# Query norm folded into the softmax scale, projection merged over both token tiles, and Newton steps moved to GpSimd

A Trainium2 kernel in Tile, reviewed for correctness before it was run.

## The reference

~~~python
import numpy as np
import jax
import jax.numpy as jnp
def _softmax(x, axis=-1):
    return jax.nn.softmax(x, axis=axis)
def _gelu(x):
    return jax.nn.gelu(x, approximate=True)
def _silu(x):
    return jax.nn.silu(x)
def _sigmoid(x):
    return jax.nn.sigmoid(x)
def _layernorm(x, axis=-1, eps=1e-05):
    m = jnp.mean(x, axis=axis, keepdims=True)
    v = jnp.var(x, axis=axis, keepdims=True)
    return (x - m) / jnp.sqrt(v + eps)
def _scatter_add(tgt, idx, src, axis=0):
    return tgt.at[idx].add(src)
def _segment_sum(src, seg, n):
    return jax.ops.segment_sum(src, seg, n)
kernel_name = 'mk_flamingo_gated_d1_seqx_r8_77eb4d'
def setup_inputs(seed: int=0):
    np.random.seed(seed)
    _w = jnp.asarray
    def _rec_inputs():
        import jax
        import jax.numpy as jnp
        _rk = jax.random.key(seed)
        x = 7.22e-05 + 1 * jax.random.normal(jax.random.fold_in(_rk, 1), (8, 256, 128), jnp.float32)
        _lenS = 256 - jax.random.randint(jax.random.fold_in(_rk, 7), (8,), 0, max(1, 256 // 4) + 1, jnp.int32)
        _lenS2 = 256 - jax.random.randint(jax.random.fold_in(_rk, 8), (8,), 0, max(1, 256 // 4) + 1, jnp.int32)
        _ctx_1024P = jax.random.normal(jax.random.fold_in(_rk, 11), (8, 16, 128), jnp.float32)
        _ctx_1024c = jax.random.dirichlet(jax.random.fold_in(_rk, 511), 0.3 * jnp.ones((16,), jnp.float32), (8, 256))
        _ctx_1024t = jnp.einsum('bsk,bkd->bsd', _ctx_1024c, _ctx_1024P)
        _ctx_1024t = _ctx_1024t * jax.lax.rsqrt(jnp.mean(jnp.square(_ctx_1024t)) + 1e-12) * 0.953939
        ctx_1024 = 4.13588e-05 + 0.999923 * (_ctx_1024t + 0.3 * jax.random.normal(jax.random.fold_in(_rk, 611), (8, 256, 128), jnp.float32))
        _g = jax.random.normal(jax.random.fold_in(_rk, 9001), (2, 1), jnp.float32)
        _g = jnp.sign(_g) * jnp.maximum(jnp.abs(_g), 1.0) + (_g == 0) * 1.0
        g_xattn = _g[0]
        g_ffn = _g[1]
        return (x, ctx_1024, g_xattn, g_ffn)
    x, ctx_1024, g_xattn, g_ffn = _rec_inputs()
    def _L0_xattn_setup():
        import jax, jax.numpy as jnp
        import numpy as np
        H = 16
        D_MODEL = 128
        D_K = D_MODEL // H
        def _split_heads(x, B, T):
            return x.reshape(B, T, H, D_K).transpose(0, 2, 1, 3)
        key = jax.random.key(seed)
        ks = jax.random.split(key, 11)
        B, T = (4, 256)
        s = 1.0 / np.sqrt(D_MODEL)
        inp = {'query': jax.random.normal(ks[0], (B, T, D_MODEL), jnp.float32), 'key': jax.random.normal(ks[1], (B, T, D_MODEL), jnp.float32), 'value': jax.random.normal(ks[2], (B, T, D_MODEL), jnp.float32), 'Wq': jax.random.normal(ks[3], (D_MODEL, D_MODEL), jnp.float32) * s, 'bq': jnp.zeros((D_MODEL,), jnp.float32), 'Wk': jax.random.normal(ks[4], (D_MODEL, D_MODEL), jnp.float32) * s, 'bk': jnp.zeros((D_MODEL,), jnp.float32), 'Wv': jax.random.normal(ks[5], (D_MODEL, D_MODEL), jnp.float32) * s, 'bv': jnp.zeros((D_MODEL,), jnp.float32), 'Wo': jax.random.normal(ks[6], (D_MODEL, D_MODEL), jnp.float32) * s, 'bo': jnp.zeros((D_MODEL,), jnp.float32)}
        return inp
    _L0_xattn_all = _L0_xattn_setup()
    _L0_xattn_in = {k: v for k, v in _L0_xattn_all.items() if k in ('Wq', 'bq', 'Wk', 'bk', 'Wv', 'bv', 'Wo', 'bo')}
    del _L0_xattn_all
    def _L0_ffn_setup():
        import jax, jax.numpy as jnp
        import numpy as np
        DIM = 128
        DEPTH = 6
        HEADS = 16
        DIM_HEAD = 64
        WINDOW = 32
        INNER = HEADS * DIM_HEAD
        DIM_INNER = int(DIM * 4 * 2 / 3)
        QK_SCALE = 8.0
        def shift_tokens(t):
            a, s = jnp.split(t, 2, -1)
            s = jnp.pad(s, ((0, 0), (1, 0), (0, 0)))[:, :-1]
            return jnp.concatenate([a, s], -1)
        def l2norm(t):
            return t / jnp.maximum(jnp.linalg.norm(t, axis=-1, keepdims=True), 1e-12)
        def rotate_half(x):
            x1, x2 = jnp.split(x, 2, -1)
            return jnp.concatenate([-x2, x1], -1)
        def rotary_tables(n):
            half = jnp.arange(0, DIM_HEAD, 2, dtype=jnp.float32)
            inv_freq = 1.0 / 10000.0 ** (half / DIM_HEAD)
            t = jnp.arange(n, dtype=jnp.float32)
            freqs = t[:, None] * inv_freq[None, :]
            freqs = jnp.concatenate([freqs, freqs], -1)
            base_scale = (half + 0.4 * DIM_HEAD) / (1.4 * DIM_HEAD)
            power = (t - n // 2) / (WINDOW // 2)
            scale = base_scale[None, :] ** power[:, None]
            scale = jnp.concatenate([scale, scale], -1)
            return (freqs, scale)
        def local_attention(q, k, v):
            b, h, n, d = q.shape
            w = WINDOW
            nw = n // w
            bq = q.reshape(b, h, nw, w, d)
            bk = k.reshape(b, h, nw, w, d)
            bv = v.reshape(b, h, nw, w, d)
            def look(t):
                p = jnp.pad(t, ((0, 0), (0, 0), (1, 0), (0, 0), (0, 0)))
                return jnp.concatenate([p[:, :, :nw], p[:, :, 1:]], axis=3)
            bk2, bv2 = (look(bk), look(bv))
            seq = jnp.arange(n).reshape(nw, w)
            seq_p = jnp.pad(seq, ((1, 0), (0, 0)), constant_values=-1)
            jt = jnp.concatenate([seq_p[:nw], seq_p[1:]], axis=1)
            it = seq[:, :, None]
            jb = jt[:, None, :]
            mask = (it < jb) | (it > jb + w) | (jb == -1)
            sim = jnp.einsum('bhwie,bhwje->bhwij', bq, bk2) * QK_SCALE
            sim = jnp.where(mask, -jnp.finfo(sim.dtype).max, sim)
            attn = jax.nn.softmax(sim, -1)
            out = jnp.einsum('bhwij,bhwje->bhwie', attn, bv2)
            return out.reshape(b, h, n, d)
        def attn_layer(x, Wqkv, qs, ksc, Wo):
            b, n, _ = x.shape
            qkv = x @ Wqkv
            q, k, v = jnp.split(qkv, 3, -1)
            sh = lambda t: t.reshape(b, n, HEADS, DIM_HEAD).transpose(0, 2, 1, 3)
            q, k, v = (sh(q), sh(k), sh(v))
            q = l2norm(q) * qs
            k = l2norm(k) * ksc
            freqs, scale = rotary_tables(n)
            cos, sin = (jnp.cos(freqs), jnp.sin(freqs))
            q = q * cos * scale + rotate_half(q) * sin * scale
            inv = 1.0 / scale
            k = k * cos * inv + rotate_half(k) * sin * inv
            out = local_attention(q, k, v)
            out = out.transpose(0, 2, 1, 3).reshape(b, n, INNER)
            return out @ Wo
        def ffn_layer(x, g, bln, W1, b1, W2, b2):
            mu = x.mean(-1, keepdims=True)
            var = ((x - mu) ** 2).mean(-1, keepdims=True)
            xn = (x - mu) / jnp.sqrt(var + 1e-05) * g + bln
            hg = xn @ W1 + b1
            a, gate = jnp.split(hg, 2, -1)
            return a * jax.nn.gelu(gate, approximate=False) @ W2 + b2
        key = jax.random.key(seed)
        ks = jax.random.split(key, 8)
        B, N = (2, 256)
        init = lambda k, shape: jax.random.normal(k, shape, jnp.float32) * 0.02
        return {'x': jax.random.normal(ks[0], (B, N, DIM), jnp.float32), 'Wqkv': init(ks[1], (DEPTH, DIM, 3 * INNER)), 'q_scale': jnp.ones((DEPTH, DIM_HEAD), jnp.float32), 'k_scale': jnp.ones((DEPTH, DIM_HEAD), jnp.float32), 'Wo': init(ks[2], (DEPTH, INNER, DIM)), 'ln_g': jnp.ones((DEPTH, DIM), jnp.float32), 'ln_b': jnp.zeros((DEPTH, DIM), jnp.float32), 'W1': init(ks[3], (DEPTH, DIM, 2 * DIM_INNER)), 'b1': jnp.zeros((DEPTH, 2 * DIM_INNER), jnp.float32), 'W2': init(ks[4], (DEPTH, DIM_INNER, DIM)), 'b2': jnp.zeros((DEPTH, DIM), jnp.float32)}
    _L0_ffn_all = _L0_ffn_setup()
    _L0_ffn_in = {k: v for k, v in _L0_ffn_all.items() if k in ('Wqkv', 'q_scale', 'k_scale', 'Wo', 'ln_g', 'ln_b', 'W1', 'b1', 'W2', 'b2')}
    del _L0_ffn_all
    return {'x': x, 'ctx_1024': ctx_1024, 'g_xattn': g_xattn, 'g_ffn': g_ffn, 'L0_xattn_Wq': _L0_xattn_in['Wq'], 'L0_xattn_bq': _L0_xattn_in['bq'], 'L0_xattn_Wk': _L0_xattn_in['Wk'], 'L0_xattn_bk': _L0_xattn_in['bk'], 'L0_xattn_Wv': _L0_xattn_in['Wv'], 'L0_xattn_bv': _L0_xattn_in['bv'], 'L0_xattn_Wo': _L0_xattn_in['Wo'], 'L0_xattn_bo': _L0_xattn_in['bo'], 'L0_ffn_Wqkv': _L0_ffn_in['Wqkv'], 'L0_ffn_q_scale': _L0_ffn_in['q_scale'], 'L0_ffn_k_scale': _L0_ffn_in['k_scale'], 'L0_ffn_Wo': _L0_ffn_in['Wo'], 'L0_ffn_ln_g': _L0_ffn_in['ln_g'], 'L0_ffn_ln_b': _L0_ffn_in['ln_b'], 'L0_ffn_W1': _L0_ffn_in['W1'], 'L0_ffn_b1': _L0_ffn_in['b1'], 'L0_ffn_W2': _L0_ffn_in['W2'], 'L0_ffn_b2': _L0_ffn_in['b2']}
def reference(x, ctx_1024, g_xattn, g_ffn, L0_xattn_Wq, L0_xattn_bq, L0_xattn_Wk, L0_xattn_bk, L0_xattn_Wv, L0_xattn_bv, L0_xattn_Wo, L0_xattn_bo, L0_ffn_Wqkv, L0_ffn_q_scale, L0_ffn_k_scale, L0_ffn_Wo, L0_ffn_ln_g, L0_ffn_ln_b, L0_ffn_W1, L0_ffn_b1, L0_ffn_W2, L0_ffn_b2):
    import jax
    import jax.numpy as jnp
    def _L0_xattn_ref(query, key, value, Wq, bq, Wk, bk, Wv, bv, Wo, bo):
        import jax, jax.numpy as jnp
        import numpy as np
        H = 16
        D_MODEL = 128
        D_K = D_MODEL // H
        def _split_heads(x, B, T):
            return x.reshape(B, T, H, D_K).transpose(0, 2, 1, 3)
        B, T, _ = query.shape
        q = _split_heads(query @ Wq.T + bq, B, T)
        k = _split_heads(key @ Wk.T + bk, B, key.shape[1])
        v = _split_heads(value @ Wv.T + bv, B, value.shape[1])
        scores = jnp.einsum('bhqd,bhkd->bhqk', q, k) / jnp.sqrt(jnp.float32(D_K)).astype(q.dtype)
        weights = jax.nn.softmax(scores, axis=-1)
        x = jnp.einsum('bhqk,bhkd->bhqd', weights, v)
        x = x.transpose(0, 2, 1, 3).reshape(B, T, H * D_K)
        return x @ Wo.T + bo
    def _L0_ffn_ref(x, Wqkv, q_scale, k_scale, Wo, ln_g, ln_b, W1, b1, W2, b2):
        import jax, jax.numpy as jnp
        import numpy as np
        DIM = 128
        DEPTH = 6
        HEADS = 16
        DIM_HEAD = 64
        WINDOW = 32
        INNER = HEADS * DIM_HEAD
        DIM_INNER = int(DIM * 4 * 2 / 3)
        QK_SCALE = 8.0
        def shift_tokens(t):
            a, s = jnp.split(t, 2, -1)
            s = jnp.pad(s, ((0, 0), (1, 0), (0, 0)))[:, :-1]
            return jnp.concatenate([a, s], -1)
        def l2norm(t):
            return t / jnp.maximum(jnp.linalg.norm(t, axis=-1, keepdims=True), 1e-12)
        def rotate_half(x):
            x1, x2 = jnp.split(x, 2, -1)
            return jnp.concatenate([-x2, x1], -1)
        def rotary_tables(n):
            half = jnp.arange(0, DIM_HEAD, 2, dtype=jnp.float32)
            inv_freq = 1.0 / 10000.0 ** (half / DIM_HEAD)
            t = jnp.arange(n, dtype=jnp.float32)
            freqs = t[:, None] * inv_freq[None, :]
            freqs = jnp.concatenate([freqs, freqs], -1)
            base_scale = (half + 0.4 * DIM_HEAD) / (1.4 * DIM_HEAD)
            power = (t - n // 2) / (WINDOW // 2)
            scale = base_scale[None, :] ** power[:, None]
            scale = jnp.concatenate([scale, scale], -1)
            return (freqs, scale)
        def local_attention(q, k, v):
            b, h, n, d = q.shape
            w = WINDOW
            nw = n // w
            bq = q.reshape(b, h, nw, w, d)
            bk = k.reshape(b, h, nw, w, d)
            bv = v.reshape(b, h, nw, w, d)
            def look(t):
                p = jnp.pad(t, ((0, 0), (0, 0), (1, 0), (0, 0), (0, 0)))
                return jnp.concatenate([p[:, :, :nw], p[:, :, 1:]], axis=3)
            bk2, bv2 = (look(bk), look(bv))
            seq = jnp.arange(n).reshape(nw, w)
            seq_p = jnp.pad(seq, ((1, 0), (0, 0)), constant_values=-1)
            jt = jnp.concatenate([seq_p[:nw], seq_p[1:]], axis=1)
            it = seq[:, :, None]
            jb = jt[:, None, :]
            mask = (it < jb) | (it > jb + w) | (jb == -1)
            sim = jnp.einsum('bhwie,bhwje->bhwij', bq, bk2) * QK_SCALE
            sim = jnp.where(mask, -jnp.finfo(sim.dtype).max, sim)
            attn = jax.nn.softmax(sim, -1)
            out = jnp.einsum('bhwij,bhwje->bhwie', attn, bv2)
            return out.reshape(b, h, n, d)
        def attn_layer(x, Wqkv, qs, ksc, Wo):
            b, n, _ = x.shape
            qkv = x @ Wqkv
            q, k, v = jnp.split(qkv, 3, -1)
            sh = lambda t: t.reshape(b, n, HEADS, DIM_HEAD).transpose(0, 2, 1, 3)
            q, k, v = (sh(q), sh(k), sh(v))
            q = l2norm(q) * qs
            k = l2norm(k) * ksc
            freqs, scale = rotary_tables(n)
            cos, sin = (jnp.cos(freqs), jnp.sin(freqs))
            q = q * cos * scale + rotate_half(q) * sin * scale
            inv = 1.0 / scale
            k = k * cos * inv + rotate_half(k) * sin * inv
            out = local_attention(q, k, v)
            out = out.transpose(0, 2, 1, 3).reshape(b, n, INNER)
            return out @ Wo
        def ffn_layer(x, g, bln, W1, b1, W2, b2):
            mu = x.mean(-1, keepdims=True)
            var = ((x - mu) ** 2).mean(-1, keepdims=True)
            xn = (x - mu) / jnp.sqrt(var + 1e-05) * g + bln
            hg = xn @ W1 + b1
            a, gate = jnp.split(hg, 2, -1)
            return a * jax.nn.gelu(gate, approximate=False) @ W2 + b2
        for i in range(DEPTH):
            x = attn_layer(shift_tokens(x), Wqkv[i], q_scale[i], k_scale[i], Wo[i]) + x
            x = ffn_layer(shift_tokens(x), ln_g[i], ln_b[i], W1[i], b1[i], W2[i], b2[i]) + x
        return x
    x = x + jnp.tanh(g_xattn[0]) * _L0_xattn_ref(_layernorm(x, axis=-1), ctx_1024, ctx_1024, L0_xattn_Wq, L0_xattn_bq, L0_xattn_Wk, L0_xattn_bk, L0_xattn_Wv, L0_xattn_bv, L0_xattn_Wo, L0_xattn_bo)
    x = x + jnp.tanh(g_ffn[0]) * _L0_ffn_ref(_layernorm(x, axis=-1), L0_ffn_Wqkv, L0_ffn_q_scale, L0_ffn_k_scale, L0_ffn_Wo, L0_ffn_ln_g, L0_ffn_ln_b, L0_ffn_W1, L0_ffn_b1, L0_ffn_W2, L0_ffn_b2)
    return x
_drawn_inputs = setup_inputs
def setup_inputs(seed=0):
    import zlib
    import numpy as np
    out = dict(_drawn_inputs(seed))
    spreads = {'L0_xattn_bq': (0.0, 0.449),
     'L0_xattn_bk': (0.0, 0.8),
     'L0_xattn_bv': (0.0, 0.1),
     'L0_xattn_bo': (0.0, 0.1),
     'L0_ffn_q_scale': (1.0, 0.2),
     'L0_ffn_k_scale': (1.0, 0.2),
     'L0_ffn_ln_g': (1.0, 0.6),
     'L0_ffn_ln_b': (0.0, 0.745),
     'L0_ffn_b1': (0.0, 0.1),
     'L0_ffn_b2': (0.0, 0.1)}
    factors = {}
    for name, (base, spread) in spreads.items():
        noise = np.random.default_rng([zlib.crc32(name.encode()), seed]).standard_normal(out[name].shape)
        drawn = base * np.exp(spread * noise) if base else spread * noise
        out[name] = jnp.asarray(drawn.astype(out[name].dtype))
    for name, factor in factors.items():
        out[name] = (out[name] * factor).astype(out[name].dtype)
    return out
~~~

## The kernel before

This version passed the check below.

~~~python
from contextlib import ExitStack
import numpy as np
import concourse.bass as bass
import concourse.tile as tile
from concourse import mybir
from concourse.masks import make_identity
from concourse._compat import with_exitstack
F32 = mybir.dt.float32
BF16 = mybir.dt.bfloat16
I32 = mybir.dt.int32
AF = mybir.ActivationFunctionType
ALU = mybir.AluOpType
AX = mybir.AxisListType
PSUM = bass.MemoryType.PSUM
P = 128
B, T, D = 8, 256, 128
NT = T // P
XH, XD = 16, 8
DEPTH, HEADS, DH, WIN = 6, 16, 64, 32
INNER = HEADS * DH
NPAIR = HEADS // 2
FF = int(D * 4 * 2 / 3)
FCH = [(0, 128), (128, 128), (256, FF - 256)]
EPS = 1e-5
MASKED = -1e30
@with_exitstack
def tile_gated_block(ctx: ExitStack, tc: tile.TileContext, a: dict, out: bass.AP):
    nc = tc.nc
    const = ctx.enter_context(tc.tile_pool(name="const", bufs=1))
    state = ctx.enter_context(tc.tile_pool(name="state", bufs=1))
    wpool = ctx.enter_context(tc.tile_pool(name="weights", bufs=2))
    small = ctx.enter_context(tc.tile_pool(name="small", bufs=4))
    ident = const.tile([P, P], F32, name="ident")
    make_identity(nc, ident)
    ident_b = const.tile([P, P], BF16, name="ident_b")
    nc.vector.tensor_copy(ident_b, ident)
    half_neg = const.tile([P, 4], F32, name="half_neg")
    nc.gpsimd.memset(half_neg, -0.5)
    gate = {}
    for n in ("g_xattn", "g_ffn"):
        raw = const.tile([P, 1], F32, name=f"raw_{n}")
        nc.gpsimd.dma_start(raw, a[n].partition_broadcast(P))
        gate[n] = const.tile([P, 1], F32, name=f"tanh_{n}")
        nc.scalar.activation(gate[n], raw, AF.Tanh)
    def load_const(name, shape, src, dtype=F32):
        t = const.tile(shape, dtype, name=name)
        nc.gpsimd.dma_start(t, src)
        return t
    rope = {
        n: load_const(n, [P, NT, DH], a[n].rearrange("(t p) d -> p t d", p=P))
        for n in ("c_cos_q", "c_sin_q", "c_cos_k", "c_sin_k")
    }
    mask = load_const("mask", [P, WIN + P], a["c_mask"], BF16)
    mask_own = const.tile([P, 4, P], BF16, name="mask_own")
    mask_ext = const.tile([P, 3, WIN + P], BF16, name="mask_ext")
    for i in range(4):
        nc.vector.tensor_copy(mask_own[:, i, :], mask[:, WIN:])
    for i in range(3):
        nc.vector.tensor_copy(mask_ext[:, i, :], mask)
    qk_scale = {
        n: load_const(n, [P, DEPTH, DH], a[f"L0_ffn_{n}"].partition_broadcast(P))
        for n in ("q_scale", "k_scale")
    }
    with nc.allow_non_contiguous_dma(reason="small vectors onto partitions"):
        ln_g = load_const("ln_g", [P, DEPTH], a["L0_ffn_ln_g"].rearrange("l p -> p l"))
        ln_b = load_const("ln_b", [P, DEPTH], a["L0_ffn_ln_b"].rearrange("l p -> p l"))
        b2 = load_const("b2", [P, DEPTH], a["L0_ffn_b2"].rearrange("l p -> p l"))
        b1 = const.tile([P, 2, 3, DEPTH], F32, name="b1")
        for s in range(2):
            for c, (o, n) in enumerate(FCH):
                nc.gpsimd.dma_start(
                    b1[:n, s, c, :],
                    a["L0_ffn_b1"][:, s * FF + o : s * FF + o + n].rearrange("l p -> p l"),
                )
    x1 = [state.tile([P, NT, D], F32, name=f"x1_{b}") for b in range(B)]
    st = [state.tile([P, T + 1], F32, name=f"st_{b}") for b in range(B)]
    for b in range(B):
        nc.gpsimd.memset(st[b][64:, 0:1], 0.0)
    def inverse_sqrt(x, least):
        x = x.rearrange("p i h -> p (i h)")
        y = small.tile([P, 2 * HEADS], F32, tag="rn", name="rn")
        t = small.tile([P, 2 * HEADS], F32, tag="rn_t", name="rn_t")
        nc.vector.tensor_scalar(x, x, least, None, ALU.max)
        yi = y.bitcast(I32)
        nc.vector.tensor_scalar(yi, x.bitcast(I32), 1, None, ALU.logical_shift_right)
        nc.vector.tensor_scalar(yi, yi, -1.0, float(0x5F3759DF), ALU.mult, ALU.add)
        for _ in range(3):
            nc.vector.tensor_tensor(t, x, y, ALU.mult)
            nc.vector.scalar_tensor_tensor(t, t, -0.5, y, ALU.mult, ALU.mult)
            nc.vector.scalar_tensor_tensor(y, t, 1.5, y, ALU.add, ALU.mult)
        return y.rearrange("p (i h) -> p i h", i=2)
    def layer_norm(dst, srcs, tag):
        n = len(srcs)
        mv = small.tile([P, n, 2], F32, tag=f"mv{tag}", name="mv")
        for i, s in enumerate(srcs):
            stats = small.tile([P, 6], F32, tag="stats", name="stats")
            nc.vector.bn_stats(stats, s)
            nc.vector.bn_aggr(mv[:, i, :], stats)
        rstd = small.tile([P, n], F32, tag=f"rstd{tag}", name="rstd")
        nc.vector.tensor_scalar(rstd, mv[:, :, 1], EPS, None, ALU.add)
        nc.gpsimd.tensor_tensor(rstd, rstd, half_neg[:, :n], ALU.pow)
        for i, s in enumerate(srcs):
            nc.vector.tensor_scalar(
                dst[:, i, :], s, mv[:, i, 0:1], rstd[:, i : i + 1], ALU.subtract, ALU.mult
            )
    def load_layer(l):
        w = {}
        w["qkv"] = wpool.tile([P, 3 * INNER], F32, tag="qkv", name="w_qkv")
        for i in range(3):
            nc.sync.dma_start(
                w["qkv"][:, i * INNER : (i + 1) * INNER],
                a["L0_ffn_Wqkv"][l][:, i * INNER : (i + 1) * INNER],
            )
        w["o"] = wpool.tile([P, NPAIR, D], F32, tag="o", name="w_o")
        nc.sync.dma_start(w["o"], a["L0_ffn_Wo"][l].rearrange("(c p) d -> p c d", p=P))
        w["1"] = wpool.tile([P, 2 * FF], F32, tag="w1", name="w_1")
        nc.sync.dma_start(w["1"], a["L0_ffn_W1"][l])
        w["2"] = wpool.tile([P, 3, D], F32, tag="w2", name="w_2")
        for c, (o, n) in enumerate(FCH):
            nc.sync.dma_start(w["2"][:n, c, :], a["L0_ffn_W2"][l][o : o + n, :])
        for s in ("q", "k"):
            sc = qk_scale[f"{s}_scale"][:, l : l + 1, :]
            for n in ("cos", "sin"):
                w[n + s] = wpool.tile([P, NT, DH], F32, tag=n + s, name=n + s)
            nc.gpsimd.tensor_tensor(
                w["cos" + s], rope[f"c_cos_{s}"], sc.to_broadcast([P, NT, DH]), ALU.mult
            )
            for lo, hi in ((0, 32), (32, 0)):
                nc.gpsimd.tensor_tensor(
                    w["sin" + s][:, :, lo : lo + 32],
                    rope[f"c_sin_{s}"][:, :, lo : lo + 32],
                    sc[:, :, hi : hi + 32].to_broadcast([P, NT, 32]),
                    ALU.mult,
                )
        return w
    with ExitStack() as c1:
        xc = c1.enter_context(tc.tile_pool(name="x_const", bufs=1))
        io = c1.enter_context(tc.tile_pool(name="x_io", bufs=2))
        wk = c1.enter_context(tc.tile_pool(name="x_work", bufs=2))
        pp = c1.enter_context(tc.tile_pool(name="x_probs", bufs=4))
        ps_s = c1.enter_context(tc.tile_pool(name="x_ps_s", bufs=3, space=PSUM))
        ps_t = c1.enter_context(tc.tile_pool(name="x_ps_t", bufs=2, space=PSUM))
        ps_o = c1.enter_context(tc.tile_pool(name="x_ps_o", bufs=1, space=PSUM))
        ps_m = c1.enter_context(tc.tile_pool(name="x_ps_m", bufs=2, space=PSUM))
        w_nat = {}
        for n in ("Wq", "Wk", "Wv", "Wo"):
            w_nat[n] = xc.tile([P, D], F32, name=f"nat_{n}")
            nc.sync.dma_start(w_nat[n], a[f"L0_xattn_{n}"])
        bias_pad = {}
        for n in ("bq", "bk"):
            bias_pad[n] = xc.tile([P, 4], F32, name=f"pad_{n}")
            nc.vector.memset(bias_pad[n], 0.0)
            src = a[f"L0_xattn_{n}"].rearrange("(g j i) -> j i g", j=4, i=XD)
            for j in range(4):
                nc.gpsimd.dma_start(bias_pad[n][32 * j : 32 * j + XD, :], src[j])
        bias_row = {}
        for n in ("bv", "bo"):
            bias_row[n] = xc.tile([P, D], F32, name=f"row_{n}")
            nc.gpsimd.dma_start(bias_row[n], a[f"L0_xattn_{n}"].partition_broadcast(P))
        w_t = {}
        for n in ("Wq", "Wk", "Wv", "Wo"):
            pt = ps_m.tile([P, D], F32, tag="m", name="pw")
            nc.tensor.transpose(pt, w_nat[n], ident)
            if n in ("Wq", "Wk"):
                w_t[n] = xc.tile([P, 4, 4, 32], F32, name=f"t_{n}")
                nc.vector.memset(w_t[n], 0.0)
                nc.vector.tensor_copy(
                    w_t[n][:, :, :, 0:XD], pt.rearrange("p (g j i) -> p g j i", g=4, j=4)
                )
            else:
                w_t[n] = xc.tile([P, D], F32, name=f"t_{n}")
                nc.vector.tensor_copy(w_t[n], pt)
        for b in range(B):
            xin = io.tile([P, NT, D], F32, tag="xin", name="xin")
            cin = io.tile([P, NT, D], F32, tag="cin", name="cin")
            nc.sync.dma_start(xin, a["x"][b].rearrange("(t p) d -> p t d", p=P))
            nc.sync.dma_start(cin, a["ctx_1024"][b].rearrange("(t p) d -> p t d", p=P))
            if b == 0:
                w = load_layer(0)
            y = wk.tile([P, NT, D], F32, tag="y", name="y")
            layer_norm(y, [xin[:, t, :] for t in range(NT)], "x")
            act_t = {}
            for n, src in (("y", y), ("c", cin)):
                pt = ps_m.tile([P, T], F32, tag="m", name="pt")
                for t in range(NT):
                    nc.tensor.transpose(pt[:, t * P : (t + 1) * P], src[:, t, :], ident)
                act_t[n] = wk.tile([P, T], F32, tag=f"{n}T", name=f"{n}T")
                nc.scalar.copy(act_t[n], pt)
            qT = wk.tile([P, 4, T], F32, tag="qT", name="qT")
            kT = wk.tile([P, 4, T], F32, tag="kT", name="kT")
            for g2 in range(2):
                for dst, wn, src, bias in (
                    (qT, "Wq", "y", "bq"),
                    (kT, "Wk", "c", "bk"),
                ):
                    pm = ps_m.tile([P, 2, T], F32, tag="m", name="pm")
                    for i in range(2):
                        g = 2 * g2 + i
                        nc.tensor.matmul(
                            pm[:, i, :],
                            w_t[wn][:, g].rearrange("p j i -> p (j i)"),
                            act_t[src],
                            start=True,
                            stop=True,
                        )
                    for i in range(2):
                        g = 2 * g2 + i
                        if dst is qT:
                            nc.vector.tensor_scalar(
                                qT[:, g, :], pm[:, i, :], bias_pad[bias][:, g : g + 1],
                                XD ** -0.5, ALU.add, ALU.mult,
                            )
                        else:
                            nc.vector.tensor_scalar(
                                kT[:, g, :], pm[:, i, :], bias_pad[bias][:, g : g + 1],
                                None, ALU.add,
                            )
            v = wk.tile([P, NT, D], F32, tag="v", name="v")
            pm = ps_m.tile([P, NT, D], F32, tag="m", name="pv")
            for t in range(NT):
                nc.tensor.matmul(
                    pm[:, t, :], act_t["c"][:, t * P : (t + 1) * P], w_t["Wv"],
                    start=True, stop=True,
                )
            nc.vector.tensor_tensor(
                v, pm, bias_row["bv"].unsqueeze(1).to_broadcast([P, NT, D]), ALU.add
            )
            y2 = wk.tile([P, NT, D], F32, tag="y2", name="y2")
            for t in range(NT):
                nmax = small.tile([P, 4, 4], F32, tag="x_nmax", name="nmax")
                sums = small.tile([P, 4, 4], F32, tag="x_sums", name="sums")
                po = ps_o.tile([P, XH, XD], F32, tag="o", name="po")
                def scores(g0, j):
                    pss = ps_s.tile([P, 2, T], F32, tag="s", name="pss")
                    for i in range(2):
                        nc.tensor.matmul(
                            pss[:, i, :],
                            qT[32 * j : 32 * j + XD, g0 + i, t * P : (t + 1) * P],
                            kT[32 * j : 32 * j + XD, g0 + i, :],
                            start=True,
                            stop=True,
                        )
                    nc.vector.tensor_reduce(
                        nmax[:, g0 : g0 + 2, j], pss, AX.X, ALU.max, negate=True
                    )
                    pr = pp.tile([P, 2, T], F32, tag="pr", name="pr")
                    for i in range(2):
                        nc.scalar.activation(
                            pr[:, i, :], pss[:, i, :], AF.Exp,
                            bias=nmax[:, g0 + i, j : j + 1],
                            accum_out=sums[:, g0 + i, j : j + 1],
                        )
                    return pr
                def values(g0, j, pr, on_act):
                    ptr = ps_t.tile([P, 2, NT, P], F32, tag="t", name="ptr")
                    for i in range(2):
                        for kt in range(NT):
                            nc.tensor.transpose(
                                ptr[:, i, kt, :], pr[:, i, kt * P : (kt + 1) * P], ident
                            )
                    prT = pp.tile([P, 2, NT, P], F32, tag="prT", name="prT")
                    if on_act:
                        nc.scalar.copy(prT, ptr)
                    else:
                        nc.vector.tensor_copy(prT, ptr)
                    for i in range(2):
                        h = 4 * (g0 + i) + j
                        for kt in range(NT):
                            nc.tensor.matmul(
                                po[:, h, :], prT[:, i, kt, :],
                                v[:, kt, h * XD : (h + 1) * XD],
                                start=(kt == 0), stop=(kt == NT - 1),
                            )
                order = [(g0, j) for g0 in (0, 2) for j in range(4)]
                pend = []
                for n, (g0, j) in enumerate(order):
                    pend.append((g0, j, scores(g0, j), n % 4 == 0))
                    if len(pend) > 2:
                        values(*pend.pop(0))
                for p in pend:
                    values(*p)
                rs = small.tile([P, XH], F32, tag="x_rs", name="rs")
                nc.vector.reciprocal(rs, sums.rearrange("p g j -> p (g j)"))
                o = wk.tile([P, XH, XD], F32, tag="o", name="o")
                nc.vector.tensor_tensor(
                    o, po, rs.unsqueeze(2).to_broadcast([P, XH, XD]), ALU.mult
                )
                pt = ps_m.tile([P, P], F32, tag="m", name="pot")
                nc.tensor.transpose(pt, o.rearrange("p h d -> p (h d)"), ident)
                oT = wk.tile([P, P], F32, tag="oT", name="oT")
                nc.scalar.copy(oT, pt)
                pm = ps_m.tile([P, D], F32, tag="m", name="pout")
                nc.tensor.matmul(pm, oT, w_t["Wo"], start=True, stop=True)
                att = wk.tile([P, D], F32, tag="att", name="att")
                nc.vector.tensor_tensor(att, pm, bias_row["bo"], ALU.add)
                nc.vector.scalar_tensor_tensor(
                    x1[b][:, t, :], att, gate["g_xattn"], xin[:, t, :], ALU.mult, ALU.add
                )
            layer_norm(y2, [x1[b][:, t, :] for t in range(NT)], "x")
            pt = ps_m.tile([P, T], F32, tag="m", name="pst")
            for t in range(NT):
                nc.tensor.transpose(pt[:, t * P : (t + 1) * P], y2[:, t, :], ident)
            nc.vector.tensor_copy(st[b][0:64, 0:T], pt[0:64, :])
            nc.vector.tensor_copy(st[b][64:128, 1 : T + 1], pt[64:128, :])
    wk = ctx.enter_context(tc.tile_pool(name="work", bufs=2))
    tmp = ctx.enter_context(tc.tile_pool(name="tmp", bufs=2))
    pp = ctx.enter_context(tc.tile_pool(name="probs", bufs=3))
    ps_p = ctx.enter_context(tc.tile_pool(name="ps_p", bufs=2, space=PSUM))
    ps_s = ctx.enter_context(tc.tile_pool(name="ps_s", bufs=2, space=PSUM))
    ps_m = ctx.enter_context(tc.tile_pool(name="ps_m", bufs=2, space=PSUM))
    prT0 = state.tile([P, HEADS, P + WIN], F32, name="prT0")
    prT1 = state.tile([P, HEADS, P], F32, name="prT1")
    nc.gpsimd.memset(prT0[: P - WIN, :, P:], 0.0)
    def add_to_stream(b, pm, bias=None):
        for lo, c in ((0, 0), (64, 1)):
            s = st[b][lo : lo + 64, c : c + T]
            if bias is None:
                nc.vector.tensor_tensor(s, pm[lo : lo + 64, :], s, ALU.add)
            else:
                nc.vector.scalar_tensor_tensor(
                    s, pm[lo : lo + 64, :], bias[lo : lo + 64, :], s, ALU.add, ALU.add
                )
    def project(b, t, w, qT, kT, v):
        xs = st[b][:, t * P : (t + 1) * P]
        ss = small.tile([P, 2, HEADS], F32, tag="ss", name="ss")
        rot = []
        for i, s in enumerate(("q", "k")):
            sq = tmp.tile([P, HEADS, DH], F32, tag="sq", name="sq", bufs=1)
            u = tmp.tile([P, HEADS, DH], F32, tag="u", name="u", bufs=3)
            r = tmp.tile([P, HEADS, DH], F32, tag="r", name="r")
            for c in range(2):
                o = i * INNER + c * 512
                hs = slice(c * 8, (c + 1) * 8)
                pj = ps_p.tile([P, 8, DH], F32, tag="pj", name="pj")
                nc.tensor.matmul(pj, xs, w["qkv"][:, o : o + 512], start=True, stop=True)
                nc.scalar.activation(sq[:, hs, :], pj, AF.Square)
                nc.vector.tensor_tensor(
                    u[:, hs, :], pj, w["cos" + s][:, t : t + 1, :].to_broadcast([P, 8, DH]),
                    ALU.mult,
                )
                swapped = pj.rearrange("p h (two d) -> p h two d", two=2)[:, :, ::-1, :]
                nc.vector.tensor_tensor(
                    r[:, hs, :].rearrange("p h (two d) -> p h two d", two=2), swapped,
                    w["sin" + s][:, t : t + 1, :]
                    .rearrange("p o (two d) -> p o two d", two=2)
                    .to_broadcast([P, 8, 2, DH // 2]),
                    ALU.mult,
                )
            nc.vector.tensor_reduce(ss[:, i, :], sq, AX.X, ALU.add)
            nc.gpsimd.tensor_tensor(u, u, r, ALU.add)
            rot.append(u)
        for c in range(2):
            o = 2 * INNER + c * 512
            pj = ps_p.tile([P, 512], F32, tag="pj", name="pv")
            nc.tensor.matmul(pj, xs, w["qkv"][:, o : o + 512], start=True, stop=True)
            nc.scalar.copy(v[:, t, c * 512 : (c + 1) * 512], pj)
        rn = inverse_sqrt(ss, 1e-24)
        for i, (eng, dst) in enumerate(((nc.vector, qT), (nc.vector, kT))):
            u = rot[i]
            eng.tensor_tensor(
                u, u, rn[:, i, :].unsqueeze(2).to_broadcast([P, HEADS, DH]), ALU.mult
            )
            uf = u.rearrange("p h d -> p (h d)")
            for c4 in range(2):
                pt = ps_m.tile([P, 4, P], F32, tag="m", name="pqt")
                for c in range(4):
                    cc = c4 * 4 + c
                    nc.tensor.transpose(pt[:, c, :], uf[:, cc * P : (cc + 1) * P], ident)
                nc.scalar.copy(dst[:, c4 * 4 : c4 * 4 + 4, t * P : (t + 1) * P], pt)
    GROUPS = ([(0, 4), (4, 4)], [(0, 3), (3, 3), (6, 2)])
    def columns(t):
        return {
            2 * (g0 + i) + par: 2 * g0 + par * n + i
            for g0, n in GROUPS[t]
            for par in range(2)
            for i in range(n)
        }
    def attend(t, qT, kT):
        nk = P if t == 0 else P + WIN
        k0 = 0 if t == 0 else P - WIN
        msk = mask_own if t == 0 else mask_ext
        nmax = small.tile([P, HEADS], F32, tag="nmax", name="nmax")
        sums = small.tile([P, HEADS], F32, tag="sums", name="sums")
        rs = small.tile([P, HEADS], F32, tag="rs", name="rs")
        def scores(g0, n):
            sl = slice(2 * g0, 2 * g0 + 2 * n)
            pss = ps_s.tile([P, 2, 512], F32, tag="s", name="pss")
            pss = pss[:, :, : n * nk].rearrange("p a (h k) -> p a h k", k=nk)
            for par in range(2):
                nc.tensor.matmul(pss[:, par], ident_b, msk[:, :n, :], start=True, stop=False)
            for i in range(n):
                for par in range(2):
                    nc.tensor.matmul(
                        pss[:, par, i, :],
                        qT[par * DH : (par + 1) * DH, g0 + i, t * P : (t + 1) * P],
                        kT[par * DH : (par + 1) * DH, g0 + i, k0 : k0 + nk],
                        start=False,
                        stop=(i == n - 1),
                    )
            nc.vector.tensor_reduce(
                nmax[:, sl].rearrange("p (a h) -> p a h", a=2), pss, AX.X, ALU.max, negate=True
            )
            pr = pp.tile([P, 8 * P], F32, tag="pr", name="pr")
            pr = pr[:, : 2 * n * nk].rearrange("p (c k) -> p c k", k=nk)
            for par in range(2):
                for i in range(n):
                    c = par * n + i
                    nc.scalar.activation(
                        pr[:, c, :], pss[:, par, i, :], AF.Exp,
                        bias=nmax[:, 2 * g0 + c : 2 * g0 + c + 1],
                        accum_out=sums[:, 2 * g0 + c : 2 * g0 + c + 1],
                    )
            nc.vector.reciprocal(rs[:, sl], sums[:, sl])
            nc.gpsimd.tensor_tensor(
                pr, pr, rs[:, sl].unsqueeze(2).to_broadcast([P, 2 * n, nk]), ALU.mult
            )
            return pr
        def transposed(g0, n, pr):
            for par in range(2):
                c0 = 2 * g0 + par * n
                pt = ps_m.tile([P, 4, P], F32, tag="m", name="ppt")
                for i in range(n):
                    nc.tensor.transpose(pt[:, i, :], pr[:, par * n + i, nk - P :], ident)
                dst = prT1 if t else prT0
                nc.vector.tensor_copy(dst[:, c0 : c0 + n, :P], pt[:, :n, :])
            if t:
                where = columns(0)
                for par in range(2):
                    for i in range(n):
                        at = where[2 * (g0 + i) + par]
                        if i and at == last + 1:
                            run += 1
                        else:
                            if i:
                                corner(par * n + i - run, last - run + 1, run, pr)
                            run = 1
                        last = at
                    corner(par * n + n - run, last - run + 1, run, pr)
        def corner(c, at, n, pr):
            nc.vector.transpose(
                prT0[P - WIN :, at : at + n, P:], pr[:WIN, c : c + n, :WIN]
            )
        pend = []
        for g in GROUPS[t]:
            pend.append((*g, scores(*g)))
            if len(pend) > 1:
                transposed(*pend.pop(0))
        for p in pend:
            transposed(*p)
    def attention(b, w):
        qT = wk.tile([P, NPAIR, T], F32, tag="qT", name="qT")
        kT = wk.tile([P, NPAIR, T], F32, tag="kT", name="kT")
        v = wk.tile([P, NT, INNER], F32, tag="v", name="v")
        oT = wk.tile([P, NPAIR, T], F32, tag="oT", name="oT", bufs=1)
        for t in range(NT):
            project(b, t, w, qT, kT, v)
        yield
        for t in range(NT):
            attend(t, qT, kT)
        col0, col1 = columns(0), columns(1)
        for c2 in range(NPAIR // 2):
            po = ps_m.tile([P, 2, T], F32, tag="m", name="po")
            for c in range(2):
                pair = 2 * c2 + c
                for kt in range(NT):
                    for par in range(2):
                        h = 2 * pair + par
                        o = po[par * DH : (par + 1) * DH, c, :]
                        nc.tensor.matmul(
                            o[:, P:] if kt else o[:, : P + WIN],
                            v[:, kt, h * DH : (h + 1) * DH],
                            prT1[:, col1[h], :] if kt else prT0[:, col0[h], :],
                            start=(kt == 0), stop=(kt == NT - 1), skip_group_check=True,
                        )
            nc.scalar.copy(oT[:, 2 * c2 : 2 * c2 + 2, :], po)
        pm = ps_m.tile([P, T], F32, tag="m", name="pwo")
        for c in range(NPAIR):
            nc.tensor.matmul(
                pm, w["o"][:, c, :], oT[:, c, :], start=(c == 0), stop=(c == NPAIR - 1)
            )
        add_to_stream(b, pm)
        yield
    def feed_forward(b0, l, w):
        tiles = [(b0 + i, t) for i in range(2) for t in range(NT)]
        n = len(tiles)
        px = ps_m.tile([P, n, P], F32, tag="m", name="px")
        for i, (b, t) in enumerate(tiles):
            nc.tensor.transpose(px[:, i, :], st[b][:, t * P : (t + 1) * P], ident)
        xn = wk.tile([P, n, D], F32, tag="xn", name="xn", bufs=1)
        layer_norm(xn, [px[:, i, :] for i in range(n)], "f")
        px = ps_m.tile([P, n, P], F32, tag="m", name="pxt")
        for i in range(n):
            nc.tensor.transpose(px[:, i, :], xn[:, i, :], ident)
        xnT = wk.tile([P, n * P], F32, tag="xnT", name="xnT")
        nc.vector.tensor_scalar(
            xnT, px.rearrange("p n t -> p (n t)"), ln_g[:, l : l + 1], ln_b[:, l : l + 1],
            ALU.mult, ALU.add,
        )
        hid = wk.tile([P, 3, n * P], F32, tag="hid", name="hid", bufs=1)
        for c, (o, m) in enumerate(FCH):
            ps = ps_s.tile([P, 2, n * P], F32, tag="s", name="pga")
            pg, pa = ps[:, 0, :], ps[:, 1, :]
            nc.tensor.matmul(
                pg[:m], w["1"][:, FF + o : FF + o + m], xnT, start=True, stop=True
            )
            gl = tmp.tile([P, n * P], F32, tag="gl", name="gl")
            nc.scalar.activation(gl[:m], pg[:m], AF.Gelu, bias=b1[:m, 1, c, l : l + 1])
            nc.tensor.matmul(pa[:m], w["1"][:, o : o + m], xnT, start=True, stop=True)
            nc.vector.scalar_tensor_tensor(
                hid[:m, c, :], pa[:m], b1[:m, 0, c, l : l + 1], gl[:m], ALU.add, ALU.mult
            )
        pm = ps_m.tile([P, n * P], F32, tag="m", name="pw2")
        for c, (o, m) in enumerate(FCH):
            nc.tensor.matmul(
                pm, w["2"][:m, c, :], hid[:m, c, :], start=(c == 0), stop=(c == 2)
            )
        for i in range(2):
            add_to_stream(b0 + i, pm[:, i * T : (i + 1) * T], b2[:, l : l + 1])
    for l in range(DEPTH):
        w_next = load_layer(l + 1) if l + 1 < DEPTH else None
        seqs = [attention(b, w) for b in range(B)]
        for b in range(B + 1):
            if b < B:
                next(seqs[b])
            if b > 0:
                next(seqs[b - 1])
        for b0 in range(0, B, 2):
            feed_forward(b0, l, w)
        w = w_next
    for b in range(B):
        res = wk.tile([P, NT, D], F32, tag="res", name="res")
        for lo, c in ((0, 0), (64, 1)):
            pt = ps_m.tile([P, NT, 64], F32, tag="m", name="pres")
            for t in range(NT):
                nc.tensor.transpose(
                    pt[:, t, :],
                    st[b][lo : lo + 64, t * P + c : (t + 1) * P + c],
                    ident[lo : lo + 64, lo : lo + 64],
                )
            nc.vector.scalar_tensor_tensor(
                res[:, :, lo : lo + 64], pt, gate["g_ffn"], x1[b][:, :, lo : lo + 64],
                ALU.mult, ALU.add,
            )
        nc.sync.dma_start(out[b].rearrange("(t p) d -> p t d", p=P), res)
def _constants():
    f = np.float32
    half = np.arange(0, DH, 2, dtype=f)
    inv_freq = f(1.0) / f(10000.0) ** (half / f(DH))
    t = np.arange(T, dtype=f)
    freqs = t[:, None] * inv_freq[None, :]
    freqs = np.concatenate([freqs, freqs], -1)
    base = (half + f(0.4 * DH)) / f(1.4 * DH)
    power = (t - f(T // 2)) / f(WIN // 2)
    scale = base[None, :] ** power[:, None]
    scale = np.concatenate([scale, scale], -1)
    cos, sin = np.cos(freqs), np.sin(freqs)
    sin = np.concatenate([-sin[:, : DH // 2], sin[:, DH // 2 :]], -1)
    qk = f(8.0)
    i, j = np.arange(P)[:, None], np.arange(P + WIN)[None, :] - WIN
    win = i // WIN * WIN
    seen = (j <= i) & (j >= i - WIN) & (j >= win - WIN)
    mask = np.where(seen, f(0.0), f(MASKED)).astype(mybir.dt.np(BF16))
    return {
        "c_cos_q": (cos * scale * qk).astype(f),
        "c_sin_q": (sin * scale * qk).astype(f),
        "c_cos_k": (cos / scale).astype(f),
        "c_sin_k": (sin / scale).astype(f),
        "c_mask": mask,
    }
def kernel(**inputs):
    import concourse.bacc as bacc
    from concourse.bass_utils import run_bass_kernel_spmd
    arrays = {n: np.ascontiguousarray(v) for n, v in inputs.items()}
    arrays.update(_constants())
    nc = bacc.Bacc("TRN2", target_bir_lowering=False, num_devices=1)
    aps = {
        n: nc.dram_tensor(f"in_{n}", v.shape, mybir.dt.from_np(v.dtype), kind="ExternalInput").ap()
        for n, v in arrays.items()
    }
    out = nc.dram_tensor("out", (B, T, D), F32, kind="ExternalOutput").ap()
    with tile.TileContext(nc) as tc:
        tile_gated_block(tc, aps, out)
    r = run_bass_kernel_spmd(nc, [{f"in_{n}": v for n, v in arrays.items()}], core_ids=[0])
    return r.results[0]["out"]
~~~

## The change

The change takes load off the Vector engine in the local-attention projection. Queries go to `qT` unnormalised, and their inverse norm is applied later as the per-row `scale` of the Exp activation, with the row maximum multiplied by the same factor. `project` now handles both token tiles of a sequence in one call, so a single `inverse_sqrt` covers all 64 norms. The Newton iterations and the key scaling run on GpSimd.

~~~diff
--- before.py
+++ after.py
@@ -75,21 +75,20 @@
     x1 = [state.tile([P, NT, D], F32, name=f"x1_{b}") for b in range(B)]
     st = [state.tile([P, T + 1], F32, name=f"st_{b}") for b in range(B)]
     for b in range(B):
         nc.gpsimd.memset(st[b][64:, 0:1], 0.0)
-    def inverse_sqrt(x, least):
-        x = x.rearrange("p i h -> p (i h)")
-        y = small.tile([P, 2 * HEADS], F32, tag="rn", name="rn")
-        t = small.tile([P, 2 * HEADS], F32, tag="rn_t", name="rn_t")
+    def inverse_sqrt(x, least, n):
+        y = small.tile([P, n], F32, tag="rn", name="rn")
+        t = small.tile([P, n], F32, tag="rn_t", name="rn_t")
         nc.vector.tensor_scalar(x, x, least, None, ALU.max)
         yi = y.bitcast(I32)
         nc.vector.tensor_scalar(yi, x.bitcast(I32), 1, None, ALU.logical_shift_right)
         nc.vector.tensor_scalar(yi, yi, -1.0, float(0x5F3759DF), ALU.mult, ALU.add)
         for _ in range(3):
-            nc.vector.tensor_tensor(t, x, y, ALU.mult)
-            nc.vector.scalar_tensor_tensor(t, t, -0.5, y, ALU.mult, ALU.mult)
-            nc.vector.scalar_tensor_tensor(y, t, 1.5, y, ALU.add, ALU.mult)
-        return y.rearrange("p (i h) -> p i h", i=2)
+            nc.gpsimd.tensor_tensor(t, x, y, ALU.mult)
+            nc.gpsimd.scalar_tensor_tensor(t, t, -0.5, y, ALU.mult, ALU.mult)
+            nc.gpsimd.scalar_tensor_tensor(y, t, 1.5, y, ALU.add, ALU.mult)
+        return y
     def layer_norm(dst, srcs, tag):
         n = len(srcs)
         mv = small.tile([P, n, 2], F32, tag=f"mv{tag}", name="mv")
         for i, s in enumerate(srcs):
@@ -319,64 +318,71 @@
             else:
                 nc.vector.scalar_tensor_tensor(
                     s, pm[lo : lo + 64, :], bias[lo : lo + 64, :], s, ALU.add, ALU.add
                 )
-    def project(b, t, w, qT, kT, v):
-        xs = st[b][:, t * P : (t + 1) * P]
-        ss = small.tile([P, 2, HEADS], F32, tag="ss", name="ss")
-        rot = []
-        for i, s in enumerate(("q", "k")):
-            sq = tmp.tile([P, HEADS, DH], F32, tag="sq", name="sq", bufs=1)
-            u = tmp.tile([P, HEADS, DH], F32, tag="u", name="u", bufs=3)
-            r = tmp.tile([P, HEADS, DH], F32, tag="r", name="r")
-            for c in range(2):
-                o = i * INNER + c * 512
-                hs = slice(c * 8, (c + 1) * 8)
-                pj = ps_p.tile([P, 8, DH], F32, tag="pj", name="pj")
-                nc.tensor.matmul(pj, xs, w["qkv"][:, o : o + 512], start=True, stop=True)
-                nc.scalar.activation(sq[:, hs, :], pj, AF.Square)
-                nc.vector.tensor_tensor(
-                    u[:, hs, :], pj, w["cos" + s][:, t : t + 1, :].to_broadcast([P, 8, DH]),
-                    ALU.mult,
-                )
-                swapped = pj.rearrange("p h (two d) -> p h two d", two=2)[:, :, ::-1, :]
-                nc.vector.tensor_tensor(
-                    r[:, hs, :].rearrange("p h (two d) -> p h two d", two=2), swapped,
-                    w["sin" + s][:, t : t + 1, :]
-                    .rearrange("p o (two d) -> p o two d", two=2)
-                    .to_broadcast([P, 8, 2, DH // 2]),
-                    ALU.mult,
-                )
-            nc.vector.tensor_reduce(ss[:, i, :], sq, AX.X, ALU.add)
-            nc.gpsimd.tensor_tensor(u, u, r, ALU.add)
-            rot.append(u)
-        for c in range(2):
-            o = 2 * INNER + c * 512
-            pj = ps_p.tile([P, 512], F32, tag="pj", name="pv")
-            nc.tensor.matmul(pj, xs, w["qkv"][:, o : o + 512], start=True, stop=True)
-            nc.scalar.copy(v[:, t, c * 512 : (c + 1) * 512], pj)
-        rn = inverse_sqrt(ss, 1e-24)
-        for i, (eng, dst) in enumerate(((nc.vector, qT), (nc.vector, kT))):
-            u = rot[i]
-            eng.tensor_tensor(
-                u, u, rn[:, i, :].unsqueeze(2).to_broadcast([P, HEADS, DH]), ALU.mult
-            )
+    def project(b, w, qT, kT, v):
+        ss = small.tile([P, NT, 2, HEADS], F32, tag="ss", name="ss")
+        def transposed(u, dst, t):
             uf = u.rearrange("p h d -> p (h d)")
             for c4 in range(2):
                 pt = ps_m.tile([P, 4, P], F32, tag="m", name="pqt")
                 for c in range(4):
                     cc = c4 * 4 + c
                     nc.tensor.transpose(pt[:, c, :], uf[:, cc * P : (cc + 1) * P], ident)
                 nc.scalar.copy(dst[:, c4 * 4 : c4 * 4 + 4, t * P : (t + 1) * P], pt)
+        keys = []
+        for t in range(NT):
+            xs = st[b][:, t * P : (t + 1) * P]
+            for i, s in ((1, "k"), (0, "q")):
+                sq = tmp.tile([P, HEADS, DH], F32, tag="sq", name="sq", bufs=1)
+                u = tmp.tile([P, HEADS, DH], F32, tag="u" + s, name="u" + s)
+                r = tmp.tile([P, HEADS, DH], F32, tag="r", name="r")
+                for c in range(2):
+                    o = i * INNER + c * 512
+                    hs = slice(c * 8, (c + 1) * 8)
+                    pj = ps_p.tile([P, 8, DH], F32, tag="pj", name="pj")
+                    nc.tensor.matmul(pj, xs, w["qkv"][:, o : o + 512], start=True, stop=True)
+                    nc.scalar.activation(sq[:, hs, :], pj, AF.Square)
+                    nc.vector.tensor_tensor(
+                        u[:, hs, :], pj,
+                        w["cos" + s][:, t : t + 1, :].to_broadcast([P, 8, DH]), ALU.mult,
+                    )
+                    swapped = pj.rearrange("p h (two d) -> p h two d", two=2)[:, :, ::-1, :]
+                    nc.vector.tensor_tensor(
+                        r[:, hs, :].rearrange("p h (two d) -> p h two d", two=2), swapped,
+                        w["sin" + s][:, t : t + 1, :]
+                        .rearrange("p o (two d) -> p o two d", two=2)
+                        .to_broadcast([P, 8, 2, DH // 2]),
+                        ALU.mult,
+                    )
+                nc.vector.tensor_reduce(ss[:, t, i, :], sq, AX.X, ALU.add)
+                nc.gpsimd.tensor_tensor(u, u, r, ALU.add)
+                if s == "q":
+                    transposed(u, qT, t)
+                else:
+                    keys.append(u)
+            for c in range(2):
+                o = 2 * INNER + c * 512
+                pj = ps_p.tile([P, 512], F32, tag="pj", name="pv")
+                nc.tensor.matmul(pj, xs, w["qkv"][:, o : o + 512], start=True, stop=True)
+                nc.scalar.copy(v[:, t, c * 512 : (c + 1) * 512], pj)
+        rn = inverse_sqrt(ss.rearrange("p t i h -> p (t i h)"), 1e-24, NT * 2 * HEADS)
+        rn = rn.rearrange("p (t i h) -> p t i h", t=NT, i=2)
+        for t, u in enumerate(keys):
+            nc.gpsimd.tensor_tensor(
+                u, u, rn[:, t, 1, :].unsqueeze(2).to_broadcast([P, HEADS, DH]), ALU.mult
+            )
+            transposed(u, kT, t)
+        return rn[:, :, 0, :]
     GROUPS = ([(0, 4), (4, 4)], [(0, 3), (3, 3), (6, 2)])
     def columns(t):
         return {
             2 * (g0 + i) + par: 2 * g0 + par * n + i
             for g0, n in GROUPS[t]
             for par in range(2)
             for i in range(n)
         }
-    def attend(t, qT, kT):
+    def attend(t, qT, kT, rq):
         nk = P if t == 0 else P + WIN
         k0 = 0 if t == 0 else P - WIN
         msk = mask_own if t == 0 else mask_ext
         nmax = small.tile([P, HEADS], F32, tag="nmax", name="nmax")
@@ -399,15 +405,21 @@
                     )
             nc.vector.tensor_reduce(
                 nmax[:, sl].rearrange("p (a h) -> p a h", a=2), pss, AX.X, ALU.max, negate=True
             )
+            rg = rq[:, t, 2 * g0 : 2 * g0 + 2 * n].rearrange("p (h a) -> p a h", a=2)
+            nc.gpsimd.tensor_tensor(
+                nmax[:, sl].rearrange("p (a h) -> p a h", a=2),
+                nmax[:, sl].rearrange("p (a h) -> p a h", a=2), rg, ALU.mult,
+            )
             pr = pp.tile([P, 8 * P], F32, tag="pr", name="pr")
             pr = pr[:, : 2 * n * nk].rearrange("p (c k) -> p c k", k=nk)
             for par in range(2):
                 for i in range(n):
                     c = par * n + i
                     nc.scalar.activation(
                         pr[:, c, :], pss[:, par, i, :], AF.Exp,
+                        scale=rg[:, par, i : i + 1],
                         bias=nmax[:, 2 * g0 + c : 2 * g0 + c + 1],
                         accum_out=sums[:, 2 * g0 + c : 2 * g0 + c + 1],
                     )
             nc.vector.reciprocal(rs[:, sl], sums[:, sl])
@@ -451,13 +463,12 @@
         qT = wk.tile([P, NPAIR, T], F32, tag="qT", name="qT")
         kT = wk.tile([P, NPAIR, T], F32, tag="kT", name="kT")
         v = wk.tile([P, NT, INNER], F32, tag="v", name="v")
         oT = wk.tile([P, NPAIR, T], F32, tag="oT", name="oT", bufs=1)
-        for t in range(NT):
-            project(b, t, w, qT, kT, v)
+        rq = project(b, w, qT, kT, v)
         yield
         for t in range(NT):
-            attend(t, qT, kT)
+            attend(t, qT, kT, rq)
         col0, col1 = columns(0), columns(1)
         for c2 in range(NPAIR // 2):
             po = ps_m.tile([P, 2, T], F32, tag="m", name="po")
             for c in range(2):
~~~

## The check

The check is the build for the chip, then a run in the instruction-level simulator with its race detector on. The run must end, and the outputs must be finite and agree with the reference within bounds. The ways it can end:

A. it passes
B. a data race: two accesses to the same memory (SBUF, PSUM or DRAM) that nothing orders, a PSUM bank conflict among them
C. a semaphore race: a wait that different increments can meet, or an increment or clear that is not ordered with a wait and can change what the wait sees
D. deadlock or hang: instructions wait on each other for ever, whether the build finds the cycle, the simulator stops, or the run times out
E. NaN or inf turns up in an output or on the way
F. wrong values: finite, but they differ from the reference by more than the check allows
G. a read of memory that was never written or still holds another tile's data, or an access out of bounds
H. the build refuses the kernel: no space, an operand or instruction that the hardware rules do not allow, or a check of the builder such as low-precision accumulation
I. the chip stops the program with an error

## The review, before the run

**Algebra.** RoPE is linear, so `1/||q||` commutes with `cos`, `sin` and the dot product. The norm comes from raw `pj` through `sq`, as before. Because `rq > 0`, `max(rq*s) = rq*max(s)`, and multiplying the negated `nmax` by `rg` gives the right bias. A masked entry becomes about -1e30 times a factor near 0.5, so Exp gives 0. Every row sees itself, so its maximum is finite. Safe.

**Indices.**
- `rg = rq[:, t, 2*g0 : 2*g0+2*n].rearrange("p (h a) -> p a h", a=2)` puts head `2*(g0+i)+par` at `[par, i]`.
- `nmax` column `par*n+i`, `pss[:, par, i]` and the `qT` partitions `par*DH` use the same layout.
- `ss` is `[P, t, i, h]` with q at `i=0` and k at `i=1`. The loop `((1, "k"), (0, "q"))` keeps `o = i * INNER` consistent.
- `rn[:, t, 1, :]` scales keys and `rn[:, :, 0, :]` is returned for queries. All 64 columns of `ss` are written before they are read.

**Slots.**
- `uk` has 2 slots, and `keys` holds exactly two tiles. Both are transposed before the next `project` writes a third.
- `uq` is consumed at once.
- `rn` now lives from `project(b)` into `attend(b)`, past `project(b+1)`. That is two live tiles against 4 slots.
- `ss` and `rn_t` die inside `project`.
- Each slot wait points to accesses earlier in the code, so no cycle appears.

**PSUM.** `ps_p` takes 2 banks, `ps_s` 2×2 and `ps_m` 2, which is 8 and unchanged. No new GpSimd instruction has a PSUM operand: `nmax`, `rg`, `u`, `x`, `y` and `t` are all in SBUF.

**Ordering.** The `nmax` chain is Vector reduce, then GpSimd multiply in place, then the ScalarE bias read. All are tile accesses that Tile orders. The `scale` read of `rn` follows GpSimd writes, and the multiply on `nmax` already depends on them. There are no hand-written semaphores.

**SBUF, bytes per partition, 32 B padding.**

| Pool | Bytes |
|---|---|
| const | 8608 |
| state | 35072 |
| weights | 45440 |
| small | 5248 |
| work | 71680 |
| tmp | 32768 |
| probs | 12288 |

The sum is 211104, about 206.2 KiB. The Trainium skill's page "SBUF — State Buffer" gives about 208 KiB usable. `uq`/`uk` with two slots each cost 4 KiB more than `u` with three, and `small` grows by 1.5 KiB. It fits with under 2 KiB to spare.

**Numerics.** The seed is unchanged, and the three Newton steps are the same arithmetic on another engine. The exponent argument gains one rounding. Wrong values are unlikely.

**Engine legality, the least trusted place.** The new lines are `nc.gpsimd.scalar_tensor_tensor(t, t, -0.5, y, ALU.mult, ALU.mult)` and its `1.5` partner. In the version that passed, every arithmetic instruction issued directly on GpSimd is a `tensor_tensor`; the others are `memset` and DMA. No line there shows that the chip build takes the fused scalar-tensor-tensor form on that engine.

One older line hints that it does not. `layer_norm` adds `EPS` with `nc.vector.tensor_scalar`, then calls `nc.gpsimd.tensor_tensor(rstd, rstd, half_neg[:, :n], ALU.pow)` against a constant tile filled with -0.5. A single GpSimd scalar instruction doing add then pow would be shorter. The detour suggests that scalar forms were unavailable on GpSimd.

The skill's "GPSIMD Engine Reference" lists `memset`, `tensor_copy` and `iota`, and describes `tensor_tensor` on GpSimd, but it never mentions the fused form there. This suspicion stays open, while the others are closed by code or by count. If the form is legal, nothing else found here should fail. `scale=rg[:, par, i : i + 1]` is a `[P, 1]` operand, which ScalarE accepts.

Chances: A 42, B 1, C 1, D 2, E 1, F 2, G 1, H 49, I 1.

Forecast: H

## The result

The version was refused by the build.

~~~text
ValueError: I-3526: Engine Pool is invalid for TensorScalarPtr instruction. Must be DVE. A scalar_tensor_tensor runs only on the Vector engine (DVE), and the compiler refuses the program. Use nc.vector.scalar_tensor_tensor
  line 535, in tile_gated_block: next(seqs[b])
  line 467, in attention: rq = project(b, w, qT, kT, v)
  line 368, in project: rn = inverse_sqrt(ss.rearrange("p t i h -> p (t i h)"), 1e-24, NT * 2 * HEADS)
  line 88, in inverse_sqrt: nc.gpsimd.scalar_tensor_tensor(t, t, -0.5, y, ALU.mult, ALU.mult)
~~~

## The repair

A later version passed the same check. Against the failing version:

~~~diff
--- before.py
+++ after.py
@@ -79,14 +79,17 @@
     def inverse_sqrt(x, least, n):
         y = small.tile([P, n], F32, tag="rn", name="rn")
         t = small.tile([P, n], F32, tag="rn_t", name="rn_t")
+        xh = small.tile([P, n], F32, tag="rn_x", name="rn_x")
         nc.vector.tensor_scalar(x, x, least, None, ALU.max)
+        nc.vector.tensor_scalar(xh, x, -0.5, None, ALU.mult)
         yi = y.bitcast(I32)
         nc.vector.tensor_scalar(yi, x.bitcast(I32), 1, None, ALU.logical_shift_right)
         nc.vector.tensor_scalar(yi, yi, -1.0, float(0x5F3759DF), ALU.mult, ALU.add)
         for _ in range(3):
-            nc.gpsimd.tensor_tensor(t, x, y, ALU.mult)
-            nc.gpsimd.scalar_tensor_tensor(t, t, -0.5, y, ALU.mult, ALU.mult)
-            nc.gpsimd.scalar_tensor_tensor(y, t, 1.5, y, ALU.add, ALU.mult)
+            nc.gpsimd.tensor_tensor(t, xh, y, ALU.mult)
+            nc.gpsimd.tensor_tensor(t, t, y, ALU.mult)
+            nc.gpsimd.tensor_scalar(t, t, 1.5, None, ALU.add)
+            nc.gpsimd.tensor_tensor(y, y, t, ALU.mult)
         return y
     def layer_norm(dst, srcs, tag):
         n = len(srcs)
~~~

## Which parts matter

Each of these was run through the same check:

- only the part of the repair at lines 82 to 83 (from `nc.vector.tensor_scalar(x, x, least, None, ALU.max)`) of the failing version: was refused by the build, as before

## Why

The fault is two lines in `inverse_sqrt`, moved from the Vector engine to GpSimd:

`nc.gpsimd.scalar_tensor_tensor(t, t, -0.5, y, ALU.mult, ALU.mult)`
`nc.gpsimd.scalar_tensor_tensor(y, t, 1.5, y, ALU.add, ALU.mult)`

The builder's message gives the rule: "A scalar_tensor_tensor runs only on the Vector engine (DVE), and the compiler refuses the program." It calls GpSimd "Pool". Operand shapes, dtypes and memory play no part in the stated reason. In the version that passed, the same two instructions stood on `nc.vector`.

The error is raised while the Python code issues instructions. The traceback runs from `next(seqs[b])` through `project` to `inverse_sqrt`. Nothing before the layer loop calls `inverse_sqrt`, and the first `next(seqs[b])` runs with `l = 0` and `b = 0`. The refusal therefore comes in the first Newton step of the first sequence. The preceding `nc.gpsimd.tensor_tensor(t, x, y, ALU.mult)` was accepted. The second fused line was never reached, but the rule as worded covers it too.

The repair removes both fused lines. Each step becomes four GpSimd instructions:

- `nc.gpsimd.tensor_tensor(t, xh, y, ALU.mult)`
- `nc.gpsimd.tensor_tensor(t, t, y, ALU.mult)`
- `nc.gpsimd.tensor_scalar(t, t, 1.5, None, ALU.add)`
- `nc.gpsimd.tensor_tensor(y, y, t, ALU.mult)`

The -0.5 moves out of the loop into `nc.vector.tensor_scalar(xh, x, -0.5, None, ALU.mult)`, which needs the new tile `xh`. The step still computes `y * (1.5 - 0.5*x*y*y)`. Scaling by -0.5 is exact at these sizes (the floor is 1e-24), so folding it in early adds no rounding.

This is a cure. The forbidden instruction is gone and the whole kernel passed the check.

The part run at lines 82 to 83 was refused as before, so preparing a halved `x` does not cure the fault by itself. Those lines only supply an operand to the new loop. The loop part was not run alone; it reads `xh` and cannot stand without it.

Moving the two fused lines back to `nc.vector`, as the message advises, should be a smaller repair: not run in this version.

The passing repair leaves the rest of the change untouched, so the merged `project`, the `scale=rg[:, par, i : i + 1]` operand and the `nmax` multiply on GpSimd did not cause the failure.

The message names the refused instruction TensorScalarPtr; the runs do not settle which other fused or pointer-scalar forms are refused on GpSimd with it. Beside `tensor_tensor`, they show that `tensor_scalar` with an immediate 1.5 and `ALU.add` is accepted.

## On a chip

The fault never reaches a chip, because the tool message says that the compiler refuses the program. Nothing shown tells what the silicon would do with such an instruction on GpSimd.

## The review in hindsight

The forecast was right, and the deciding step was to list what the passing version issued on GpSimd: "every arithmetic instruction issued directly on GpSimd is a `tensor_tensor`". That left the two `scalar_tensor_tensor` lines as the only new instruction form on that engine, and the build stopped at the first of them.

The supporting argument had a flaw. From `layer_norm` the review concluded: "The detour suggests that scalar forms were unavailable on GpSimd." The repair issues `nc.gpsimd.tensor_scalar(t, t, 1.5, None, ALU.add)` and passes, so that reading was too broad. A detour in older code is weak evidence of what an engine forbids, and here it pointed to a wider rule than the real one.

The other suspicions were closed correctly as far as the run shows. The SBUF count left under 2 KiB to spare. The repair's `xh` adds four slots of 256 bytes, or 1 KiB per partition, and still builds.

## What to carry to other kernels

When a change moves instructions from one engine to another, check each instruction form against the target engine; arithmetic that is right on one engine may be refused on another. List the forms that the target engine already runs in a passing version and treat every new one as unproven. `scalar_tensor_tensor` belongs to the Vector engine only. On GpSimd the same step can be built from `tensor_tensor` and an immediate `tensor_scalar`, as the passing repair does.
